# A change to a kernel

A Trainium2 kernel in Tile for eight cores. Each change is traced through the code before it is run; then its result is given, and at the end why.

## The inputs

From the reference program:

~~~python
kernel_name = 'mk_prb_d1_jaxref_r4_0970cb'
_drawn_inputs = setup_float32
def setup_float32(seed: int=0):
    np.random.seed(seed)
    _w = jnp.asarray
    def _L0_attn_setup():
        import jax, jax.numpy as jnp
        import numpy as np
        B, L, D = (2, 512, 256)
        H, HD = (16, 64)
        LD = 64
        key = jax.random.key(0)
        ks = jax.random.split(key, 6)
        s = lambda fan_in: 1.0 / np.sqrt(fan_in)
        x_bld = jax.random.normal(ks[0], (B, L, D), dtype=jnp.float32)
        Wq = jax.random.normal(ks[1], (D, H, HD), dtype=jnp.float32) * s(D)
        Wkv_down = jax.random.normal(ks[2], (D, LD), dtype=jnp.float32) * s(D)
        Wk_up = jax.random.normal(ks[3], (LD, H, HD), dtype=jnp.float32) * s(LD)
        Wv_up = jax.random.normal(ks[4], (LD, H, HD), dtype=jnp.float32) * s(LD)
        Wout = jax.random.normal(ks[5], (H, HD, D), dtype=jnp.float32) * s(H * HD)
        return {'x_bld': x_bld, 'Wq': Wq, 'Wkv_down': Wkv_down, 'Wk_up': Wk_up, 'Wv_up': Wv_up, 'Wout': Wout}
    _L0_attn_in = _L0_attn_setup()
    def _L0_ffn_setup():
        import jax, jax.numpy as jnp
        import numpy as np
        D_MODEL = 256
        key = jax.random.key(0)
        k_x, k_w, k_a1, k_a2 = jax.random.split(key, 4)
        x = jax.random.normal(k_x, (4, 512, D_MODEL), dtype=jnp.float32)
        weight = jax.random.normal(k_w, (D_MODEL, D_MODEL), dtype=jnp.float32) * 0.02
        aux_weight1 = jax.random.normal(k_a1, (D_MODEL, D_MODEL), dtype=jnp.float32) * 0.02
        aux_weight2 = jax.random.normal(k_a2, (D_MODEL, D_MODEL), dtype=jnp.float32) * 0.02
        bias = jnp.zeros((D_MODEL,), dtype=jnp.float32)
        return {'x': x, 'weight': weight, 'aux_weight1': aux_weight1, 'aux_weight2': aux_weight2, 'bias': bias}
    _L0_ffn_in = _L0_ffn_setup()
    _d = {'L0_attn_x_bld': _L0_attn_in['x_bld'], 'L0_attn_Wq': _L0_attn_in['Wq'], 'L0_attn_Wkv_down': _L0_attn_in['Wkv_down'], 'L0_attn_Wk_up': _L0_attn_in['Wk_up'], 'L0_attn_Wv_up': _L0_attn_in['Wv_up'], 'L0_attn_Wout': _L0_attn_in['Wout'], 'L0_ffn_weight': _L0_ffn_in['weight'], 'L0_ffn_aux_weight1': _L0_ffn_in['aux_weight1'], 'L0_ffn_aux_weight2': _L0_ffn_in['aux_weight2'], 'L0_ffn_bias': _L0_ffn_in['bias']}
    _x0 = _d['L0_attn_x_bld']
    _d['L0_attn_x_bld'] = jax.random.normal(jax.random.fold_in(jax.random.key(0), 1), (8, 1024, 256), dtype=_x0.dtype)
    del _x0
    return _d
def setup_float32(seed=0):
    import zlib
    import numpy as np
    out = dict(_drawn_inputs(seed))
    spreads = {'L0_ffn_bias': (0.0, 0.1)}
    factors = {}
    for name, (base, spread) in spreads.items():
        noise = np.random.default_rng([zlib.crc32(name.encode()), seed]).standard_normal(out[name].shape)
        drawn = base * np.exp(spread * noise) if base else spread * noise
        out[name] = jnp.asarray(drawn.astype(out[name].dtype))
    for name, factor in factors.items():
        out[name] = (out[name] * factor).astype(out[name].dtype)
    return out
def setup_inputs():
    return {k: jnp.asarray(v).astype(jnp.bfloat16) for k, v in setup_float32(0).items()}
~~~

## The kernel

This version passes the check below.

~~~python
import concourse.tile as tile
from concourse import bass, mybir
from concourse.libnrt import PhysicalAddress
from concourse.replica_groups import get_dma_mask_from_physical, logical_to_physical_core_id
BF = mybir.dt.bfloat16
F32 = mybir.dt.float32
ACT = mybir.ActivationFunctionType
ALU = mybir.AluOpType
ET = mybir.EngineType
NC = 4
ORDER = (3, 2, 1, 0)
LAST = ORDER[-1]
def input_shard_spec():
    return {"L0_attn_x_bld": (("core_a", "core_b", "hbm"), None, None)}
def kernel(tc, ins, outs):
    nc = tc.nc
    x = ins["L0_attn_x_bld"]
    out = outs[0]
    with (
        tc.sbuf_pool(name="const", bufs=1) as cp,
        tc.sbuf_pool(name="work", bufs=2) as wp,
        tc.sbuf_pool(name="pp", bufs=8) as pp,
        tc.psum_pool(name="ps", bufs=1) as sps,
        tc.psum_pool(name="po", bufs=1) as ops,
        tc.psum_pool(name="pm", bufs=1) as mps,
    ):
        msgs = [[2 * c, 2 * c + 1] for c in ORDER[:-1]] + [[2 * LAST], [2 * LAST + 1]]
        recv = [cp.tile([128, 8, len(m), 256], BF, name=f"recv{i}") for i, m in enumerate(msgs)]
        with tc.collective(replica_groups=[list(range(8))], shared_outs=[r[:] for r in recv], sems=NC + 1) as cc:
            with tc.manual_schedule(engines={ET.PE, ET.Activation, ET.DVE, ET.Pool}):
                body(tc, nc, cc, ins, x, out, recv, cp, wp, pp, sps, ops, mps)
def body(tc, nc, cc, ins, x, out, recv, cp, wp, pp, sps, ops, mps):
    warm = cp.tile([128, 512], BF, name="warm")
    nc.vector.memset(warm[:], 0.0)
    x_sb = cp.tile([128, 8, 256], BF, name="x_sb")
    xr = x[0].rearrange("(t p) d -> p t d", p=128)
    kw_sb = cp.tile([64, 1024], BF, name="kw_sb")
    wv_sb = cp.tile([64, 1024], BF, name="wv_sb")
    wq_sb = cp.tile([128, 2, 1024], BF, name="wq_sb")
    wqr = ins["L0_attn_Wq"].rearrange("(c p) h k -> p c (h k)", p=128)
    wd_sb = cp.tile([128, 2, 2, 64], BF, name="wd_sb")
    wdr = ins["L0_attn_Wkv_down"].rearrange("(c p) l -> p c l", p=128)
    wo_sb = cp.tile([128, 8, 256], BF, name="wo_sb")
    w1_sb = cp.tile([128, 2, 256], BF, name="w1_sb")
    w2_sb = cp.tile([128, 2, 256], BF, name="w2_sb")
    w3_sb = cp.tile([128, 2, 256], BF, name="w3_sb")
    bias_sb = cp.tile([128, 256], BF, name="bias_sb")
    ident = cp.tile([128, 128], BF, name="ident")
    def ld_x(i, eng):
        eng.dma_start(out=x_sb[:, 2 * i:2 * i + 2, :], in_=xr[:, 2 * i:2 * i + 2, :])
    ld_x(3, nc.sync)
    nc.scalar.dma_start(out=kw_sb[:], in_=ins["L0_attn_Wk_up"].rearrange("c h k -> c (h k)"))
    ld_x(0, nc.sync)
    nc.scalar.dma_start(out=wq_sb[:, :, 0:512], in_=wqr[:, :, 0:512])
    ld_x(1, nc.sync)
    nc.scalar.dma_start(out=wd_sb[:, :, 0, :], in_=wdr)
    ld_x(2, nc.sync)
    nc.sync.dma_start(out=wq_sb[:, :, 512:1024], in_=wqr[:, :, 512:1024])
    nc.sync.dma_start(out=wv_sb[:], in_=ins["L0_attn_Wv_up"].rearrange("c h k -> c (h k)"))
    nc.sync.dma_start(out=wo_sb[:], in_=ins["L0_attn_Wout"].rearrange("(j s) k o -> (s k) j o", s=2))
    nc.sync.dma_start(out=w1_sb[:], in_=ins["L0_ffn_weight"].rearrange("(c p) o -> p c o", p=128))
    nc.sync.dma_start(out=w2_sb[:], in_=ins["L0_ffn_aux_weight1"].rearrange("(c p) o -> p c o", p=128))
    nc.sync.dma_start(out=w3_sb[:], in_=ins["L0_ffn_aux_weight2"].rearrange("(c p) o -> p c o", p=128))
    nc.sync.dma_start(out=bias_sb[:], in_=ins["L0_ffn_bias"][None, :].to_broadcast([128, 256]))
    nhalf = cp.tile([128, 2], F32, name="nhalf")
    nc.gpsimd.memset(nhalf[:], -0.5)
    nc.gpsimd.memset(ident[:], 1.0)
    nc.gpsimd.affine_select(out=ident[:], in_=ident[:], pattern=[[-1, 128]], compare_op=ALU.is_equal,
                            fill=0.0, base=0, channel_multiplier=1)
    wkbd = cp.tile([128, 8, 128], BF, name="wkbd")
    wvbd = cp.tile([128, 8, 128], BF, name="wvbd")
    nc.vector.memset(wkbd[:], 0.0)
    nc.vector.memset(wvbd[:], 0.0)
    lat_aug = cp.tile([128, 8, 65], BF, name="lat_aug")
    nc.vector.memset(lat_aug[:, :, 64:65], 1.0)
    flip = [0]
    def stage(shape, dt):
        flip[0] += 1
        n = ("m", "s0", "o", "s1", "s2")[flip[0] % 5]
        return {"m": mps, "o": ops}.get(n, sps).tile(shape, dt, name=n)
    def stage2(shape, dt):
        flip[0] += 1
        return (mps, sps)[flip[0] % 2].tile(shape, dt, name=("m", "s2")[flip[0] % 2])
    def stage_m(shape, dt):
        return ops.tile(shape, dt, name="o")
    def misc(shape, dt):
        return mps.tile(shape, dt, name="m")
    st = cp.tile([128, 8, 6], F32, name="st")
    mv = cp.tile([128, 8, 2], F32, name="mv")
    rstd = cp.tile([128, 8, 1], F32, name="rstd")
    xn = cp.tile([128, 8, 256], BF, name="xn")
    xnT = cp.tile([128, 2, 1024], BF, name="xnT")
    def ln_stats(i):
        for t in (2 * i, 2 * i + 1):
            nc.vector.bn_stats(out=st[:, t, :], in_=x_sb[:, t, :])
            nc.vector.bn_aggr(out=mv[:, t, :], in_=st[:, t, :])
        t2 = slice(2 * i, 2 * i + 2)
        nc.gpsimd.tensor_scalar_add(rstd[:, t2, :], mv[:, t2, 1:2], 1e-5)
        nc.gpsimd.tensor_tensor(out=rstd[:, t2, :], in0=rstd[:, t2, :], in1=nhalf[:, :, None], op=ALU.pow)
    def ln_norm(i, eng):
        for t in (2 * i, 2 * i + 1):
            eng.tensor_scalar(out=xn[:, t, :], in0=x_sb[:, t, :], scalar1=mv[:, t, 0:1],
                              scalar2=rstd[:, t, :], op0=ALU.subtract, op1=ALU.mult)
    def evac(eng, out_, in_):
        if eng == "A":
            nc.scalar.copy(out=out_, in_=in_)
        else:
            nc.vector.tensor_copy(out=out_, in_=in_)
    def xn_t(i, alloc, eng):
        pt = alloc([128, 2, 2, 128], BF)
        for c in range(2):
            for k in range(2):
                nc.tensor.transpose(pt[:, c, k, :], xn[:, 2 * i + k, c * 128:(c + 1) * 128], ident[:])
        evac(eng, xnT[:, :, i * 256:(i + 1) * 256], pt[:].rearrange("p c k q -> p c (k q)"))
    wqT = cp.tile([128, 8, 2, 128], BF, name="wqT")
    wqk = cp.tile([128, 2, 8, 128], BF, name="wqk")
    wvo = cp.tile([128, 8, 256], BF, name="wvo")
    w12T = cp.tile([128, 2, 256], BF, name="w12T")
    w1T = cp.tile([128, 2, 256], BF, name="w1T")
    wf = cp.tile([128, 2, 256], BF, name="wf")
    xf = cp.tile([128, 8, 256], F32, name="xf")
    def kv_t(dst, src, alloc, engs):
        pt = alloc([128, 8, 64], BF)
        for j in range(8):
            nc.tensor.transpose(pt[:, j, :], src[:, j * 128:(j + 1) * 128], ident[0:64, 0:64])
        for a in range(2):
            for s in range(2):
                h = slice(s * 64, s * 64 + 64)
                evac(engs[a], dst[h, 4 * a:4 * a + 4, h], pt[h, 4 * a:4 * a + 4, :])
    def wq_t(jj, alloc, eng):
        pt = alloc([128, 2, 2, 128], BF)
        for k in range(2):
            for c in range(2):
                nc.tensor.transpose(pt[:, k, c, :], wq_sb[:, c, (2 * jj + k) * 128:(2 * jj + k + 1) * 128], ident[:])
        evac(eng, wqT[:, 2 * jj:2 * jj + 2].rearrange("p a b c -> p (a b c)"), pt[:].rearrange("p a b c -> p (a b c)"))
    def wqk_mm(half, c, alloc, eng):
        pw = alloc([128, 4, 128], F32)
        for i in range(4):
            j = 4 * half + i
            nc.tensor.matmul(pw[:, i, :], lhsT=wqT[:, j, c, :], rhs=wkbd[:, j, :], start=True, stop=True)
        evac(eng, wqk[:, c, 4 * half:4 * half + 4, :], pw[:])
    latT = cp.tile([128, 1024], BF, name="latT")
    def lat(i, alloc, engs):
        pl = alloc([128, 384], F32)
        q = slice(i * 256, i * 256 + 256)
        for c in range(2):
            nc.tensor.matmul(pl[:, 0:256], lhsT=wd_sb[:, c, :, :].rearrange("p a l -> p (a l)"),
                             rhs=xnT[:, c, q], start=(c == 0), stop=(c == 1))
        for k in range(2):
            t = 2 * i + k
            for c in range(2):
                nc.tensor.matmul(pl[:, 256 + 64 * k:320 + 64 * k], lhsT=xnT[:, c, t * 128:(t + 1) * 128],
                                 rhs=wd_sb[:, c, 0, :], start=(c == 0), stop=(c == 1))
        evac(engs[0], latT[:, q], pl[:, 0:256])
        evac(engs[1], lat_aug[:, 2 * i:2 * i + 2, 0:64], pl[:, 256:384].rearrange("p (a b) -> p a b", a=2))
    def wvo_mm(i, eng="D"):
        pw = misc([128, 2, 256], F32)
        for k in range(2):
            nc.tensor.matmul(pw[:, k, :], lhsT=wvbd[:, 2 * i + k, :], rhs=wo_sb[:, 2 * i + k, :], start=True, stop=True)
        evac(eng, wvo[:, 2 * i:2 * i + 2], pw[:])
    def w1_t():
        pt = misc([128, 2, 2, 128], BF)
        for c in range(2):
            for k in range(2):
                nc.tensor.transpose(pt[:, k, c, :], w1_sb[:, c, k * 128:(k + 1) * 128], ident[:])
        nc.vector.tensor_copy(out=w1T[:].rearrange("p a b -> p (a b)"), in_=pt[:].rearrange("p a b c -> p (a b c)"))
    def wf_mm(dst, lh, rh):
        pw = misc([128, 2, 256], F32)
        for m in range(2):
            for c in range(2):
                nc.tensor.matmul(pw[:, m, :], lhsT=lh[:, c, m * 128:(m + 1) * 128], rhs=rh[:, c, :],
                                 start=(c == 0), stop=(c == 1))
        nc.vector.tensor_copy(out=dst[:], in_=pw[:])
    hbs = {}
    def ffn_a(i):
        pf = misc([128, 2, 256], F32)
        for k in range(2):
            for c in range(2):
                t = 2 * i + k
                nc.tensor.matmul(pf[:, k, :], lhsT=xnT[:, c, t * 128:(t + 1) * 128], rhs=wf[:, c, :],
                                 start=(c == 0), stop=(c == 1))
        hbs[i] = wp.tile([128, 2, 256], F32, name="hb")
        nc.vector.tensor_add(hbs[i][:], pf[:], bias_sb[:, None, :].to_broadcast([128, 2, 256]))
    def ffn_b(i):
        nc.scalar.activation(out=hbs[i][:], in_=hbs[i][:], func=ACT.Tanh)
        nc.gpsimd.tensor_add(xf[:, 2 * i:2 * i + 2, :], hbs[i][:], x_sb[:, 2 * i:2 * i + 2, :])
    qT = cp.tile([128, NC, 8, 256], BF, name="qT")
    def qproj2(c, j, eng="D", alloc=misc):
        pq = alloc([128, 2, 256], F32)
        for i in range(2):
            for k in range(2):
                nc.tensor.matmul(pq[:, i, :], lhsT=wqk[:, k, j + i, :], rhs=xnT[:, k, c * 256:(c + 1) * 256],
                                 start=(k == 0), stop=(k == 1))
        evac(eng, qT[:, c, j:j + 2, :], pq[:])
    def qproj(c, j, pq):
        for k in range(2):
            nc.tensor.matmul(pq, lhsT=wqk[:, k, j, :], rhs=xnT[:, k, c * 256:(c + 1) * 256],
                             start=(k == 0), stop=(k == 1))
        return lambda: nc.vector.tensor_copy(out=qT[:, c, j, :], in_=pq)
    rall = cp.tile([128, NC, 8, 2, 2], F32, name="rall")
    outt = cp.tile([128, NC, 2, 256], BF, name="outt")
    ons = {c: cp.tile([128, 2, 8, 128], BF, name=f"on{c}") for c in range(NC)}
    oTs = {c: cp.tile([128, 8, 256], BF, name=f"oT{c}") for c in range(NC)}
    def y_half(c, qb):
        py = misc([128, 256], F32)
        for j in range(8):
            nc.tensor.matmul(py[:], lhsT=oTs[c][:, j, qb * 128:(qb + 1) * 128], rhs=wvo[:, j, :],
                             start=(j == 0), stop=(j == 7))
        nc.vector.tensor_add(outt[:, c, qb], py[:], xf[:, 2 * c + qb, :])
    def send(ci, c, tt):
        lo, hi = tt[0] - 2 * c, tt[-1] - 2 * c + 1
        for arm in tc.SwitchCoreId([ET.Pool, ET.SP], n=128):
            me = arm.logical % 8
            base = arm.logical - me
            dst = logical_to_physical_core_id(base, arm.node_id_4)
            dpa = PhysicalAddress.from_phys(dst, node_id=arm.node_id_4)
            if me == 0:
                orr = out.rearrange("b (t p) d -> p b t d", p=128)
                nc.sync.dma_start(out=orr[:, 0, tt[0]:tt[-1] + 1, :], in_=outt[:, c, lo:hi])
            else:
                mask = get_dma_mask_from_physical(arm.pa.phys, dst)
                cc.remote_dma(recv[ci][:, me], outt[:, c, lo:hi], remote_sem=cc.sems[ci],
                              pid=dpa.pnc, routing_id=dpa.rid, dma_engine_mask=mask)
    def receive(ci, tt, engs):
        for arm in tc.SwitchCoreId([ET.Pool, ET.SP, ET.Activation], n=128):
            me = arm.logical % 8
            base = arm.logical - me
            dst = logical_to_physical_core_id(base, arm.node_id_4)
            if me == 0:
                cc.wait_entry_barrier(synchronizes=[recv[ci][:]])
                inc = 0
                for r in range(1, 8):
                    p = logical_to_physical_core_id(base + r, arm.node_id_4)
                    inc += bin(get_dma_mask_from_physical(p, dst)).count("1")
                cc.wait_inc(cc.sems[ci], inc, acquire=[recv[ci][:]])
                orr = out.rearrange("b (t p) d -> p b t d", p=128)
                for i, t in enumerate(tt):
                    engs[i].dma_start(out=orr[:, 1:8, t, :], in_=recv[ci][:, 1:8, i, :])
    sflip = [0]
    def s_part(c, j, g):
        sflip[0] += 1
        n = sflip[0] % (2 if c == LAST else 3)
        sp = sps.tile([128, 2, 512], F32, name=f"s{n}")
        pt = pp.tile([128, 2, 512], BF, name="pt")
        if g < c:
            blocks = [(2 * g, 0, 0), (2 * g + 1, 256, 0)]
            w = 512
        else:
            blocks = [(2 * c, 0, 0), (2 * c + 1, 256, 128)]
            w = 384
        for kb, col, q0 in blocks:
            for s in range(2):
                h = slice(s * 64, s * 64 + 64)
                nc.tensor.matmul(sp[:, s, col:col + 256 - q0], lhsT=latT[h, kb * 128:(kb + 1) * 128],
                                 rhs=qT[h, c, j, q0:256], start=True, stop=True)
        nc.scalar.activation(out=pt[:, :, 0:w], in_=sp[:, :, 0:w], func=ACT.Exp, scale=0.125)
        if g == c:
            v = pt[:].rearrange("p s (b q) -> p s b q", b=2)[:, :, :, 0:128]
            nc.gpsimd.affine_select(out=v, in_=v, pattern=[[0, 2], [0, 2], [1, 128]], compare_op=ALU.is_ge,
                                    fill=0.0, base=0, channel_multiplier=-1)
        return pt, blocks
    pos = {}
    seen = {}
    def pv_part(c, j, pt, blocks):
        first = (c, j) not in pos
        if first:
            pos[c, j] = (misc if c == LAST and j % 2 else stage_m)([128, 2, 2, 65], F32)
            seen[c, j] = 0
        po = pos[c, j]
        for kb, col, q0 in blocks:
            for qb in range(q0 // 128, 2):
                for s in range(2):
                    o = col + qb * 128 - q0
                    nc.tensor.matmul(po[:, qb, s, :], lhsT=pt[:, s, o:o + 128], rhs=lat_aug[:, kb, :],
                                     start=first, stop=True, skip_group_check=True)
                    first = False
        seen[c, j] += 1
        if seen[c, j] == c + 1:
            nc.vector.reciprocal(out=rall[:, c, j], in_=po[:, :, :, 64])
            nc.vector.tensor_mul(ons[c][:, :, j, :].rearrange("p b (s k) -> p b s k", s=2), po[:, :, :, 0:64],
                                 rall[:, c, j][:, :, :, None].to_broadcast([128, 2, 2, 64]))
            return True
        return False
    def tr(items, extra=()):
        pt = misc([128, 2, 2, 256], BF)
        for i, (c, j) in enumerate(items):
            for qb in range(2):
                nc.tensor.transpose(pt[:, 0, i, qb * 128:(qb + 1) * 128], ons[c][:, qb, j, :], ident[:])
        ev = [f(pt[:, 1].bitcast(F32).rearrange("p a b -> p (a b)")) for f in extra]
        for i, (c, j) in enumerate(items):
            nc.vector.tensor_copy(out=oTs[c][:, j, :], in_=pt[:, 0, i, :])
        for e in ev:
            e()
    ws = sps.tile([128, 2, 512], F32, name="s2")
    for _ in range(6):
        nc.tensor.matmul(ws[:, 0, :], lhsT=warm[:, 0:128], rhs=warm[:], start=True, stop=True)
    def dummy(n):
        pd = mps.tile([128, 256], F32, name="m")
        for _ in range(n):
            nc.tensor.matmul(pd[:], lhsT=warm[:, 0:128], rhs=warm[:, 0:256], start=True, stop=True)
    ln_stats(3)
    kv_t(wkbd, kw_sb, stage, "AA")
    wq_t(0, stage, "A")
    wq_t(1, stage, "A")
    ln_stats(0)
    nc.gpsimd.tensor_copy(out=wd_sb[:, :, 1, :], in_=wd_sb[:, :, 0, :])
    ln_norm(3, nc.vector)
    xn_t(3, stage, "A")
    ln_stats(1)
    wqk_mm(0, 0, stage, "A")
    wqk_mm(0, 1, stage, "A")
    ln_norm(0, nc.vector)
    xn_t(0, stage, "A")
    ln_stats(2)
    lat(3, stage, "DD")
    qproj2(3, 0, "A", stage)
    ln_norm(1, nc.vector)
    lat(0, stage, "DD")
    xn_t(1, stage, "A")
    ln_norm(2, nc.vector)
    G = []
    for c in ORDER:
        for j in range(8):
            G += [(c, j, g) for g in [c] + list(range(c))]
    B = [G[i:i + 2] for i in range(0, len(G), 2)]
    nb = len(B)
    start = {c: min(b for b in range(nb) if any(g[0] == c for g in B[b])) for c in ORDER}
    fill = {}
    def L(f, *a):
        return lambda *b: f(*a, *b)
    PRE, MID, POST = 0, 1, 2
    ext = {}
    def put(b, pos, f):
        fill.setdefault((b, pos), []).append(f)
    def place(slots, fs):
        n = len(slots)
        for i, f in enumerate(fs):
            put(*slots[(i * n) // len(fs)], f)
    c1, c2, c3 = (start[c] for c in ORDER[1:])
    put(0, POST, L(lat, 1, misc, "DD"))
    put(0, POST, L(xn_t, 2, stage_m, "D"))
    put(0, POST, L(lat, 2, misc, "DD"))
    put(0, POST, L(wq_t, 2, stage_m, "D"))
    put(1, PRE, L(wq_t, 3, misc, "D"))
    put(1, PRE, L(qproj2, 3, 2, "D", stage_m))
    put(1, POST, L(wqk_mm, 1, 0, misc, "D"))
    put(2, PRE, L(wqk_mm, 1, 1, misc, "D"))
    put(3, POST, L(qproj2, 3, 4))
    put(4, PRE, L(qproj2, 3, 6))
    for k in range(NC - 1):
        for j in range(8):
            ext[ORDER[k], j] = L(qproj, ORDER[k + 1], j)
    place([(b, PRE) for b in range(6, c1 + 1, 2)][:6],
          [L(kv_t, wvbd, wv_sb, misc, "DD"), L(w1_t), L(wvo_mm, 0), L(wf_mm, w12T, w2_sb, w1T), L(wvo_mm, 1),
           L(wf_mm, wf, w12T, w3_sb)])
    sl = [(c1, PRE)]
    for b in range(c1, c2, 3):
        sl += [(b + 1, POST), (b + 2, MID)]
    place(sl, [L(wvo_mm, 2), L(wvo_mm, 3), L(ffn_a, 3), L(ffn_a, 2), L(y_half, 3, 0), L(y_half, 3, 1),
               L(ffn_a, 1), L(ffn_a, 0)])
    for i, d in ((3, 4), (2, 6), (1, 11), (0, 13)):
        put(c1 + d, POST, L(ffn_b, i))
    put(c2 + 2, POST, L(y_half, 2, 0))
    put(c2 + 4, POST, L(y_half, 2, 1))
    put(c3 + 2, MID, L(y_half, 1, 0))
    put(c3 + 3, MID, L(y_half, 1, 1))
    for k, b in ((0, c2), (1, c2 + 7), (2, c3 + 4)):
        c = ORDER[k]
        put(b, POST, L(send, k, c, (2 * c, 2 * c + 1)))
    for k, b in ((0, c2 + 3), (1, c3 + 3), (2, c3 + 5)):
        c = ORDER[k]
        put(b, POST, L(receive, k, (2 * c, 2 * c + 1), (nc.sync, nc.sync)))
    ylast = {}
    def tail_tile():
        if 0 not in ylast:
            ylast[0] = sps.tile([128, 2, 512], F32, name="s2")
        return ylast[0]
    def y_last(j):
        py = tail_tile()[:, 0, :].rearrange("p (b d) -> p b d", b=2)
        for qb in range(2):
            nc.tensor.matmul(py[:, qb, :], lhsT=oTs[LAST][:, j, qb * 128:(qb + 1) * 128], rhs=wvo[:, j, :],
                             start=(j == 0 and qb == 0), stop=(j == 7), skip_group_check=True)
    tsl = [0]
    def tr_last(items):
        pt = tail_tile()[:, 1, :].bitcast(BF)
        for (c, j) in items:
            o = 256 * (tsl[0] % 4)
            tsl[0] += 1
            for qb in range(2):
                nc.tensor.transpose(pt[:, o + qb * 128:o + (qb + 1) * 128], ons[c][:, qb, j, :], ident[:])
            nc.vector.tensor_copy(out=oTs[c][:, j, :], in_=pt[:, o:o + 256])
    pend = {}
    done, older, ys = [], [], []
    b = 0
    while b < nb or pend or done or older or ys:
        if b < nb:
            pend[b] = [(g, s_part(*g)) for g in B[b]]
        pv = sorted(pend.pop(b - 1, []), key=lambda z: (z[0][1], z[0][2] == z[0][0]))
        if b > nb:
            older, done = older + done, []
        last = older and older[0][0] == LAST
        if older and not last:
            tr(older, [ext[d] for d in older if d in ext])
        for j in ys:
            y_last(j)
        ys = []
        for f in fill.pop((b, PRE), []):
            f()
        new = []
        for i in range(2):
            if i < len(pv):
                (g, (pt, blocks)) = pv[i]
                if pv_part(g[0], g[1], pt, blocks):
                    new.append(g[:2])
            if i == 0:
                if last:
                    tr_last(older)
                    ys = [j for (c, j) in older]
                for f in fill.pop((b, MID), []):
                    f()
        done, older = new, done
        for f in fill.pop((b, POST), []):
            f()
        b += 1
    assert not fill, fill
    c = LAST
    for qb in range(2):
        nc.vector.tensor_add(outt[:, c, qb], tail_tile()[:, 0, 256 * qb:256 * qb + 256], xf[:, 2 * c + qb, :])
        send(NC - 1 + qb, c, (2 * c + qb,))
    receive(NC - 1, (2 * c,), (nc.sync,))
    receive(NC, (2 * c + 1,), (nc.scalar,))
~~~

## The check

Each version is built for the chip and then run in the instruction-level simulator with its race detector on. The run must end, and the outputs must be finite and agree with the reference within bounds. A version can fail by a data race, a semaphore race, a deadlock, NaN or inf, wrong values, a read of memory that it has not written, or a refusal by the build. The simulator fills memory that was never written with NaN and refuses most reads of bytes that still belong to an earlier tile. Tile gives a tile its slot at its first write; tiles of one tag take their slots in the order in which the code first writes them, while other ready work may be reordered; a deadlock over slots is found when the kernel is built.

## Change 1, to the kernel above

~~~diff
--- before.py
+++ after.py
@@ -19,7 +19,7 @@
     with (
         tc.sbuf_pool(name="const", bufs=1) as cp,
         tc.sbuf_pool(name="work", bufs=2) as wp,
-        tc.sbuf_pool(name="pp", bufs=8) as pp,
+        tc.sbuf_pool(name="pp", bufs=12) as pp,
         tc.psum_pool(name="ps", bufs=1) as sps,
         tc.psum_pool(name="po", bufs=1) as ops,
         tc.psum_pool(name="pm", bufs=1) as mps,
@@ -78,13 +78,9 @@
         flip[0] += 1
         n = ("m", "s0", "o", "s1", "s2")[flip[0] % 5]
         return {"m": mps, "o": ops}.get(n, sps).tile(shape, dt, name=n)
-    def stage2(shape, dt):
-        flip[0] += 1
-        return (mps, sps)[flip[0] % 2].tile(shape, dt, name=("m", "s2")[flip[0] % 2])
-    def stage_m(shape, dt):
-        return ops.tile(shape, dt, name="o")
+    bank = ["m"]
     def misc(shape, dt):
-        return mps.tile(shape, dt, name="m")
+        return {"m": mps, "o": ops}[bank[0]].tile(shape, dt, name=bank[0])
     st = cp.tile([128, 8, 6], F32, name="st")
     mv = cp.tile([128, 8, 2], F32, name="mv")
     rstd = cp.tile([128, 8, 1], F32, name="rstd")
@@ -179,24 +175,19 @@
                 t = 2 * i + k
                 nc.tensor.matmul(pf[:, k, :], lhsT=xnT[:, c, t * 128:(t + 1) * 128], rhs=wf[:, c, :],
                                  start=(c == 0), stop=(c == 1))
-        hbs[i] = wp.tile([128, 2, 256], F32, name="hb")
+        hbs[i] = cp.tile([128, 2, 256], F32, name=f"hb{i}")
         nc.vector.tensor_add(hbs[i][:], pf[:], bias_sb[:, None, :].to_broadcast([128, 2, 256]))
     def ffn_b(i):
         nc.scalar.activation(out=hbs[i][:], in_=hbs[i][:], func=ACT.Tanh)
         nc.gpsimd.tensor_add(xf[:, 2 * i:2 * i + 2, :], hbs[i][:], x_sb[:, 2 * i:2 * i + 2, :])
     qT = cp.tile([128, NC, 8, 256], BF, name="qT")
-    def qproj2(c, j, eng="D", alloc=misc):
+    def qproj(c, j, eng="D", alloc=misc):
         pq = alloc([128, 2, 256], F32)
         for i in range(2):
             for k in range(2):
                 nc.tensor.matmul(pq[:, i, :], lhsT=wqk[:, k, j + i, :], rhs=xnT[:, k, c * 256:(c + 1) * 256],
                                  start=(k == 0), stop=(k == 1))
         evac(eng, qT[:, c, j:j + 2, :], pq[:])
-    def qproj(c, j, pq):
-        for k in range(2):
-            nc.tensor.matmul(pq, lhsT=wqk[:, k, j, :], rhs=xnT[:, k, c * 256:(c + 1) * 256],
-                             start=(k == 0), stop=(k == 1))
-        return lambda: nc.vector.tensor_copy(out=qT[:, c, j, :], in_=pq)
     rall = cp.tile([128, NC, 8, 2, 2], F32, name="rall")
     outt = cp.tile([128, NC, 2, 256], BF, name="outt")
     ons = {c: cp.tile([128, 2, 8, 128], BF, name=f"on{c}") for c in range(NC)}
@@ -236,10 +227,7 @@
                 orr = out.rearrange("b (t p) d -> p b t d", p=128)
                 for i, t in enumerate(tt):
                     engs[i].dma_start(out=orr[:, 1:8, t, :], in_=recv[ci][:, 1:8, i, :])
-    sflip = [0]
-    def s_part(c, j, g):
-        sflip[0] += 1
-        n = sflip[0] % (2 if c == LAST else 3)
+    def s_part(c, j, g, n):
         sp = sps.tile([128, 2, 512], F32, name=f"s{n}")
         pt = pp.tile([128, 2, 512], BF, name="pt")
         if g < c:
@@ -264,7 +252,7 @@
     def pv_part(c, j, pt, blocks):
         first = (c, j) not in pos
         if first:
-            pos[c, j] = (misc if c == LAST and j % 2 else stage_m)([128, 2, 2, 65], F32)
+            pos[c, j] = misc([128, 2, 2, 65], F32)
             seen[c, j] = 0
         po = pos[c, j]
         for kb, col, q0 in blocks:
@@ -281,16 +269,11 @@
                                  rall[:, c, j][:, :, :, None].to_broadcast([128, 2, 2, 64]))
             return True
         return False
-    def tr(items, extra=()):
-        pt = misc([128, 2, 2, 256], BF)
-        for i, (c, j) in enumerate(items):
-            for qb in range(2):
-                nc.tensor.transpose(pt[:, 0, i, qb * 128:(qb + 1) * 128], ons[c][:, qb, j, :], ident[:])
-        ev = [f(pt[:, 1].bitcast(F32).rearrange("p a b -> p (a b)")) for f in extra]
-        for i, (c, j) in enumerate(items):
-            nc.vector.tensor_copy(out=oTs[c][:, j, :], in_=pt[:, 0, i, :])
-        for e in ev:
-            e()
+    def tr(c, j):
+        pt = misc([128, 256], BF)
+        for qb in range(2):
+            nc.tensor.transpose(pt[:, qb * 128:(qb + 1) * 128], ons[c][:, qb, j, :], ident[:])
+        nc.vector.tensor_copy(out=oTs[c][:, j, :], in_=pt[:])
     ws = sps.tile([128, 2, 512], F32, name="s2")
     for _ in range(6):
         nc.tensor.matmul(ws[:, 0, :], lhsT=warm[:, 0:128], rhs=warm[:], start=True, stop=True)
@@ -313,63 +296,11 @@
     xn_t(0, stage, "A")
     ln_stats(2)
     lat(3, stage, "DD")
-    qproj2(3, 0, "A", stage)
+    qproj(3, 0, "A", stage)
     ln_norm(1, nc.vector)
     lat(0, stage, "DD")
     xn_t(1, stage, "A")
     ln_norm(2, nc.vector)
-    G = []
-    for c in ORDER:
-        for j in range(8):
-            G += [(c, j, g) for g in [c] + list(range(c))]
-    B = [G[i:i + 2] for i in range(0, len(G), 2)]
-    nb = len(B)
-    start = {c: min(b for b in range(nb) if any(g[0] == c for g in B[b])) for c in ORDER}
-    fill = {}
-    def L(f, *a):
-        return lambda *b: f(*a, *b)
-    PRE, MID, POST = 0, 1, 2
-    ext = {}
-    def put(b, pos, f):
-        fill.setdefault((b, pos), []).append(f)
-    def place(slots, fs):
-        n = len(slots)
-        for i, f in enumerate(fs):
-            put(*slots[(i * n) // len(fs)], f)
-    c1, c2, c3 = (start[c] for c in ORDER[1:])
-    put(0, POST, L(lat, 1, misc, "DD"))
-    put(0, POST, L(xn_t, 2, stage_m, "D"))
-    put(0, POST, L(lat, 2, misc, "DD"))
-    put(0, POST, L(wq_t, 2, stage_m, "D"))
-    put(1, PRE, L(wq_t, 3, misc, "D"))
-    put(1, PRE, L(qproj2, 3, 2, "D", stage_m))
-    put(1, POST, L(wqk_mm, 1, 0, misc, "D"))
-    put(2, PRE, L(wqk_mm, 1, 1, misc, "D"))
-    put(3, POST, L(qproj2, 3, 4))
-    put(4, PRE, L(qproj2, 3, 6))
-    for k in range(NC - 1):
-        for j in range(8):
-            ext[ORDER[k], j] = L(qproj, ORDER[k + 1], j)
-    place([(b, PRE) for b in range(6, c1 + 1, 2)][:6],
-          [L(kv_t, wvbd, wv_sb, misc, "DD"), L(w1_t), L(wvo_mm, 0), L(wf_mm, w12T, w2_sb, w1T), L(wvo_mm, 1),
-           L(wf_mm, wf, w12T, w3_sb)])
-    sl = [(c1, PRE)]
-    for b in range(c1, c2, 3):
-        sl += [(b + 1, POST), (b + 2, MID)]
-    place(sl, [L(wvo_mm, 2), L(wvo_mm, 3), L(ffn_a, 3), L(ffn_a, 2), L(y_half, 3, 0), L(y_half, 3, 1),
-               L(ffn_a, 1), L(ffn_a, 0)])
-    for i, d in ((3, 4), (2, 6), (1, 11), (0, 13)):
-        put(c1 + d, POST, L(ffn_b, i))
-    put(c2 + 2, POST, L(y_half, 2, 0))
-    put(c2 + 4, POST, L(y_half, 2, 1))
-    put(c3 + 2, MID, L(y_half, 1, 0))
-    put(c3 + 3, MID, L(y_half, 1, 1))
-    for k, b in ((0, c2), (1, c2 + 7), (2, c3 + 4)):
-        c = ORDER[k]
-        put(b, POST, L(send, k, c, (2 * c, 2 * c + 1)))
-    for k, b in ((0, c2 + 3), (1, c3 + 3), (2, c3 + 5)):
-        c = ORDER[k]
-        put(b, POST, L(receive, k, (2 * c, 2 * c + 1), (nc.sync, nc.sync)))
     ylast = {}
     def tail_tile():
         if 0 not in ylast:
@@ -389,40 +320,177 @@
             for qb in range(2):
                 nc.tensor.transpose(pt[:, o + qb * 128:o + (qb + 1) * 128], ons[c][:, qb, j, :], ident[:])
             nc.vector.tensor_copy(out=oTs[c][:, j, :], in_=pt[:, o:o + 256])
-    pend = {}
-    done, older, ys = [], [], []
-    b = 0
-    while b < nb or pend or done or older or ys:
-        if b < nb:
-            pend[b] = [(g, s_part(*g)) for g in B[b]]
-        pv = sorted(pend.pop(b - 1, []), key=lambda z: (z[0][1], z[0][2] == z[0][0]))
-        if b > nb:
-            older, done = older + done, []
-        last = older and older[0][0] == LAST
-        if older and not last:
-            tr(older, [ext[d] for d in older if d in ext])
-        for j in ys:
-            y_last(j)
-        ys = []
-        for f in fill.pop((b, PRE), []):
-            f()
-        new = []
-        for i in range(2):
-            if i < len(pv):
-                (g, (pt, blocks)) = pv[i]
-                if pv_part(g[0], g[1], pt, blocks):
-                    new.append(g[:2])
-            if i == 0:
-                if last:
-                    tr_last(older)
-                    ys = [j for (c, j) in older]
-                for f in fill.pop((b, MID), []):
-                    f()
-        done, older = new, done
-        for f in fill.pop((b, POST), []):
-            f()
-        b += 1
-    assert not fill, fill
+    G = []
+    for c in ORDER:
+        for j in range(8):
+            G += [(c, j, g) for g in [c] + list(range(c))]
+    B = [G[i:i + 2] for i in range(0, len(G), 2)]
+    nb = len(B)
+    start = {c: min(b for b in range(nb) if any(g[0] == c for g in B[b])) for c in ORDER}
+    X2PE, PE2X, SW, COL = 0.16, 0.20, 0.217, 0.000513
+    T = {"pe": 9.2, "A": 9.2, "D": 9.8, "Pool": 9.2}
+    rdy = {("q", ORDER[0], 0): 9.2, ("q", ORDER[0], 1): 9.2, ("lat", 3): 9.2, ("lat", 0): 9.8, "xn1": 9.8, "xn3": 9.0,
+           "xn0": 9.0, "wq0": 9.0, "wo": 10.0, "w1": 10.5}
+    free = {"o": 9.2, "m": 9.2, 0: 9.2, 1: 9.2, 2: 9.2}
+    fillers = []
+    def F(name, cols, f, deps, evs, outs, deadline=99):
+        fillers.append(dict(name=name, cost=cols * COL, f=f, deps=deps, evs=evs, outs=outs, dl=deadline))
+    def L(f, *a):
+        return lambda: f(*a)
+    def q_fill(c, j, dl):
+        F(f"q{c}{j}", 1024, L(qproj, c, j), [f"xn{c}", "wqk%d" % (j // 4)] if j >= 4 else [f"xn{c}"], [("D", 0.6)],
+          [("q", c, j), ("q", c, j + 1)], dl)
+    def lat_fill(i):
+        F(f"lat{i}", 768, L(lat, i, misc, "DD"), [f"xn{i}"], [("D", 0.331), ("D", 0.2)], [("lat", i)], 0)
+    c1, c2, c3 = (start[c] for c in ORDER[1:])
+    lat_fill(1)
+    F("xn2", 512, L(xn_t, 2, misc, "D"), [], [("D", 0.331)], ["xn2"], 0)
+    lat_fill(2)
+    F("wqt2", 512, L(wq_t, 2, misc, "D"), [], [("D", 0.331)], ["wqt2"], 2)
+    q_fill(ORDER[0], 2, 2)
+    F("wqt3", 512, L(wq_t, 3, misc, "D"), [], [("D", 0.331)], ["wqt3"], 3)
+    F("wqk10", 512, L(wqk_mm, 1, 0, misc, "D"), ["wqt2", "wqt3"], [("D", 0.598)], ["wqk10"], 4)
+    F("wqk11", 512, L(wqk_mm, 1, 1, misc, "D"), ["wqt2", "wqt3"], [("D", 0.598)], ["wqk1"], 5)
+    q_fill(ORDER[0], 4, 6)
+    q_fill(ORDER[0], 6, 8)
+    F("kvt", 1300, L(kv_t, wvbd, wv_sb, misc, "DD"), ["wo"], [("D", 0.8)], ["wvbd"], 12)
+    F("w1t", 512, L(w1_t), ["w1"], [("D", 0.331)], ["w1T"])
+    F("wvo0", 512, L(wvo_mm, 0), ["wvbd"], [("D", 0.598)], ["wvo0"])
+    F("w12", 1024, L(wf_mm, w12T, w2_sb, w1T), ["w1T"], [("D", 0.598)], ["w12"])
+    F("wvo1", 512, L(wvo_mm, 1), ["wvbd"], [("D", 0.598)], ["wvo1"])
+    F("wf", 1024, L(wf_mm, wf, w12T, w3_sb), ["w12"], [("D", 0.598)], ["wf"])
+    F("wvo2", 512, L(wvo_mm, 2), ["wvbd"], [("D", 0.598)], ["wvo2"])
+    F("wvo3", 512, L(wvo_mm, 3), ["wvbd"], [("D", 0.598)], ["wvo"])
+    for k, j in enumerate((0, 2, 4, 6)):
+        q_fill(ORDER[1], j, c1 + k)
+    for i in ORDER:
+        F(f"ffn{i}", 1024, L(ffn_a, i), ["wf", f"xn{i}"], [("D", 0.598)], [("hb", i)])
+    for n in range(1, NC):
+        if n > 1:
+            for k, j in enumerate((0, 2, 4, 6)):
+                q_fill(ORDER[n], j, start[ORDER[n]] - 3 + k)
+        c = ORDER[n - 1]
+        for qb in range(2):
+            F(f"y{c}{qb}", 2048, L(y_half, c, qb), ["wvo", ("xf", c)] + [("oT", c, j) for j in range(8)],
+              [("D", 0.335)], [("y", c, qb)], start[ORDER[n]] + 4 if n < NC - 1 else 99)
+    def run_evs(pe_end, evs, outs):
+        t = pe_end
+        for e, us in evs:
+            T[e] = max(T[e], pe_end + PE2X) + us
+            t = max(t, T[e])
+        for o in outs:
+            rdy[o] = t
+        return t
+    pvq, nextS = [], 0
+    trq, yq = [], []
+    hbq = list(ORDER)
+    sendq = [(k, ORDER[k]) for k in range(NC - 1)]
+    recvq = []
+    left = {}
+    def housekeeping():
+        if hbq:
+            i = hbq[0]
+            if ("hb", i) in rdy and rdy["hb", i] + 0.3 <= T["A"]:
+                hbq.pop(0)
+                ffn_b(i)
+                T["A"] += 0.52
+                T["Pool"] = max(T["Pool"], T["A"] + 0.18) + 1.1
+                rdy["xf", i] = T["Pool"]
+        if sendq:
+            k, c = sendq[0]
+            if all(("y", c, qb) in rdy and rdy["y", c, qb] + 0.3 <= T["pe"] for qb in range(2)):
+                sendq.pop(0)
+                send(k, c, (2 * c, 2 * c + 1))
+                recvq.append((T["pe"] + 4.5, k, c))
+        if recvq and recvq[0][0] <= T["pe"]:
+            _, k, c = recvq.pop(0)
+            receive(k, (2 * c, 2 * c + 1), (nc.sync, nc.sync))
+    while nextS < nb or pvq or trq or yq or fillers:
+        housekeeping()
+        pe = T["pe"]
+        cand = []
+        if nextS < nb and len(pvq) < 7:
+            gs = B[nextS]
+            need = [("q", g[0], g[1]) for g in gs] + [("lat", g[2]) for g in gs]
+            slots = [0, 1] if gs[0][0] == LAST else [0, 1, 2]
+            slots = sorted(slots, key=lambda n: free[n])[:len(gs)]
+            if all(n in rdy for n in need):
+                st = max([pe] + [rdy[n] + X2PE for n in need] + [free[slots[0]] + X2PE, free[slots[-1]] + X2PE - 0.37])
+                cand.append((st - 0.35, 0, st, "S", slots))
+        bk = min(("o", "m"), key=lambda n: free[n])
+        bt = free[bk] + X2PE
+        if pvq:
+            g, pt, blocks, ready = pvq[0]
+            st = max(pe, ready + X2PE, bt if g[:2] not in pos else 0)
+            cand.append((st - (1.0 if len(pvq) > 3 else 0.3), 1, st, "PV", None))
+        if trq:
+            c, j = trq[0]
+            st = max(pe, rdy["on", c, j] + X2PE, bt if c != LAST else 0)
+            cand.append((st - (0.3 if c == LAST else 0.1), 2, st, "T", None))
+        if yq and "wvo" in rdy:
+            st = max(pe, rdy["oT", LAST, yq[0]] + X2PE, (free[2] + X2PE) if 0 not in ylast else 0)
+            cand.append((st - 0.05, 3, st, "Y", None))
+        for f in fillers:
+            if all(d in rdy for d in f["deps"]):
+                st = max([pe, bt] + [rdy[d] + X2PE for d in f["deps"]])
+                bonus = 1.5 if f["dl"] <= nextS else 0.0
+                cand.append((st - bonus, 4, st, "F", f))
+                break
+        if not cand:
+            raise RuntimeError("scheduler is stuck")
+        _, _, st, kind, arg = min(cand, key=lambda z: z[:3])
+        if kind == "S":
+            t = st + SW / 2
+            for g, n in zip(gs, arg):
+                pt, blocks = s_part(*g, n)
+                diag = g[2] == g[0]
+                t = max(t, free[n] + X2PE) + (0.197 if diag else 0.262)
+                T["A"] = max(T["A"], t + PE2X) + (0.691 if diag else 0.904)
+                free[n] = T["A"]
+                ready = T["A"]
+                if diag:
+                    T["Pool"] = max(T["Pool"], T["A"] + 0.18) + 0.58
+                    ready = T["Pool"]
+                pvq.append((g, pt, blocks, ready))
+            pvq.sort(key=lambda z: (ORDER.index(z[0][0]), z[0][1], z[0][2] == z[0][0]))
+            T["pe"] = t + SW / 2
+            nextS += 1
+        elif kind == "PV":
+            g, pt, blocks, ready = pvq.pop(0)
+            if g[:2] not in pos:
+                bank[0] = bk
+                left[g[:2]] = bk
+                free[bk] = 1e9
+            T["pe"] = st + (0.2 if g[2] == g[0] else 0.266)
+            if pv_part(g[0], g[1], pt, blocks):
+                t = run_evs(T["pe"], [("D", 0.22), ("D", 0.335)], [("on",) + g[:2]])
+                free[left[g[:2]]] = t
+                trq.append(g[:2])
+        elif kind == "T":
+            c, j = trq.pop(0)
+            T["pe"] = st + 0.132
+            if c == LAST:
+                tr_last([(c, j)])
+                yq.append(j)
+            else:
+                bank[0] = bk
+                tr(c, j)
+            t = run_evs(T["pe"], [("D", 0.198)], [("oT", c, j)])
+            if c != LAST:
+                free[bk] = t
+        elif kind == "Y":
+            y_last(yq.pop(0))
+            T["pe"] = st + 0.263
+        else:
+            fillers.remove(arg)
+            bank[0] = bk
+            arg["f"]()
+            T["pe"] = st + arg["cost"]
+            free[bk] = run_evs(T["pe"], arg["evs"], arg["outs"])
+    while sendq or recvq or hbq:
+        T["pe"] += 1.0
+        T["A"] = max(T["A"], T["pe"])
+        housekeeping()
     c = LAST
     for qb in range(2):
         nc.vector.tensor_add(outt[:, c, qb], tail_tile()[:, 0, 256 * qb:256 * qb + 256], xf[:, 2 * c + qb, :])
~~~

### Trace

1. Hunks in order.
 - `pp` goes from 8 to 12 slots of 2 KiB.
 - `stage2` and `stage_m` go; `misc` picks tag "m" or "o" through `bank[0]`.
 - `hb` moves from `wp` to four `cp` tiles.
 - `qproj2` becomes `qproj`, and the old `qproj` goes.
 - `s_part` takes its slot `n` as an argument.
 - `pv_part` allocates `po` through `misc`.
 - `tr` handles one (c, j) in a `[128, 256]` BF tile.
 - The fixed `put`/`fill` table becomes a greedy loop over estimated times, with a list `fillers`, queues `pvq`, `trq`, `yq`, and `housekeeping` for tanh, send and receive.

2. Space. `pp` grows 8 KiB and `hb` 4 KiB net. The const tiles add to about 143 KiB including 32 KiB of `recv`; with 8 of `hb`, 24 of `pp` and `warm` the sum is near 176 KiB. The Trainium skill's SBUF page leaves about 208 KiB usable. PSUM: s0, s1, s2 are `[128, 2, 512]` F32, 2 banks each, plus one each for "o" and "m": 8. The largest tile now routed to either tag is `[128, 2, 256]` F32, 2 KiB, one bank. It fits.

3. Names. Does the loop's `st = max(...)` break `ln_stats`, which closes over the tile `st`? All four `ln_stats` calls come before the first rebinding, so the tile is what they use. `out`, `pp`, `ops`, `x` and `lat` are not rebound in `body`. Removed names `stage2`, `stage_m`, `qproj2`, `ext` and `put` have no remaining caller. `qproj(3, 0, "A", stage)` matches the new signature.

4. Batches. Parts per c = 3, 2, 1, 0 number 32, 24, 16, 8, so pairs number 16, 12, 8, 4: `nb` = 40 and c1, c2, c3 = 16, 28, 36. No pair crosses a c boundary, so `gs[0][0] == LAST` gives the right slot list for both members.

5. First trips. Pair 0 is (3,0,3), (3,0,0): needs q(3,0), lat 3 and lat 0, all emitted and in `rdy`. Pair 1 is (3,0,1), (3,0,2): lat 1 and lat 2 are missing, so S is no candidate until fillers `lat1`, `xn2`, `lat2` run. `lat1` depends on "xn1", present, and `xn2` has no dependency, with `ln_norm(2)` emitted earlier. Each filler appends its outputs only after its code was emitted.

6. Can a filler read bytes not yet written in program order? q with j = 4, 6 needs "wqk1", set by `wqk11`, whose list predecessor `wqk10` has the same deps and is taken first. j = 0, 2 read half 0, emitted before the loop. `wvo3` sets "wvo" after `wvo0` to `wvo2`, again same deps and earlier in the list. `ffn` needs "wf", which follows "w12" and "w1T". `y_half` needs "wvo", ("xf", c) set after `ffn_b`, and eight ("oT", c, j) set after `tr`. Writers precede readers.

7. Could `raise RuntimeError("scheduler is stuck")` be reached? `y` fillers wait for `xf`, which waits for `rdy["hb", i] + 0.3 <= T["A"]`, and `T["A"]` moves with S and tanh. By the model, c = 3 costs ACT about 27 µs against PE 8 × 2.55 = 20.4, and c = 2 another 20. Fillers through the four `ffn` cost about 11 µs of PE, so they fit well before the 65 µs of exponentials end. `xf` for 3, 2, 1 exists long before the `y` of c = 1 needs it. `hb` 0 is needed by no filler and is drained at the latest by the trailing `while`. A sticking state is not found.

8. Two open accumulators in "o" and "m" would leave no bank for other work. `pvq.sort` orders by c, j, diagonal last, and S emits G in order. For c = 2, pair 1 is (2,0,1), (2,1,2): when (2,1,2) enters, every part of (2,0) is already queued ahead. So (c, j) finishes before (c, j+1) opens; one bank at most has `free[bk] = 1e9`, and `bk` is the other for `tr` and fillers. The bank comes back at `free[left[g[:2]]] = t` after the normalising multiply was emitted. No allocation on an open bank is placed ahead of its own release.

9. Slots of `pp`. `len(pvq) < 7` admits S with at most 6 waiting, so 8 after it. A diagonal waits behind at most 3 later parts of its group; strict rotation would span about 11 at most, within 12. Each exp therefore finds a slot whose reader is earlier in PE order.

10. Accumulation bits. The first matmul has `start=first`, later ones none, in four disjoint column sets of one bank. The Trainium skill's PSUM page says a first matmul clears the bank's bits and an unset column is overwritten, so whichever part comes first, each column starts fresh. Nothing else is written in that bank while it is open. `rall` and the multiply run when `seen` reaches c + 1, after all parts were emitted.

11. Tail tile. The first `tr_last` comes after a LAST part was processed, so all S with slot 2 are emitted; later S use [0, 1]. Its two halves are different banks. `yq` is filled in j order 0 to 7, so `start=(j == 0 and qb == 0)` is first and the qb = 1 columns overwrite. `tr_last` reuses a 256-column window after four items, with the copy of the old one emitted directly after its transposes and tracked on the same tile.

12. `tr` writes 256 BF columns and copies exactly these to `oTs[c][:, j, :]`. `s_part` reads and writes the same columns as before: 512 or 384.

13. Sends and receives. `send(k)` is emitted after both `y` halves of c; `receive(k)` enters `recvq` only then. Each k keeps its own `cc.sems[k]` and `recv[k]`, each sent once per core with the same mask sum. Does core 0's blocking wait stop a sender? The other cores' sends depend on their own `outt`, not on that wait. The trailing loop empties `sendq`, `recvq` and `hbq` before the final adds, so `xf` of c = 0 is written first. The internals of `cc` are left out.

14. Pool `work` now holds no tile; nothing printed makes an empty pool an error, and it holds no slots.

15. Forecast: no fault was met. The riskiest new access is `po` alternating between "o" and "m" among fillers; it is closed by `free[bk] = 1e9` with the in-order `pvq`. Remaining doubt lies in the greedy loop's untraced middle and the empty pool. The version should pass.

Verdict before the run: it passes the check (chance of passing: 86 in 100).

### Result

The version passed the check.

## Why change 1 passed

A near version deadlocked:

~~~text
concourse.bass_interp.DeadlockException: Deadlock detected!
Tile hb_1394 (needed by I-1395, InstTensorTensor from kernel.py::179) is waiting for a slot of tag 'hb' (without tag= or offset=, a tile's tag is its name) of pool 'work' (bufs=2); all of that tag's slots are held by hb_1376, hb_1387.
Tile o_1403 (needed by I-1404, InstMatmult from kernel.py::188) is waiting for a slot of tag 'o' (without tag= or offset=, a tile's tag is its name) of pool 'po' (bufs=1); all of that tag's slots are held by o_1389.
If the tiles on a line above must be live at the same time, raise bufs= for their tag or give some of them another tag.
[cut]
~~~

From that version to this one:

~~~diff
--- before.py
+++ after.py
@@ -20,5 +20,5 @@
         tc.sbuf_pool(name="const", bufs=1) as cp,
         tc.sbuf_pool(name="work", bufs=2) as wp,
-        tc.sbuf_pool(name="pp", bufs=8) as pp,
+        tc.sbuf_pool(name="pp", bufs=12) as pp,
         tc.psum_pool(name="ps", bufs=1) as sps,
         tc.psum_pool(name="po", bufs=1) as ops,
@@ -176,5 +176,5 @@
                 nc.tensor.matmul(pf[:, k, :], lhsT=xnT[:, c, t * 128:(t + 1) * 128], rhs=wf[:, c, :],
                                  start=(c == 0), stop=(c == 1))
-        hbs[i] = wp.tile([128, 2, 256], F32, name="hb")
+        hbs[i] = cp.tile([128, 2, 256], F32, name=f"hb{i}")
         nc.vector.tensor_add(hbs[i][:], pf[:], bias_sb[:, None, :].to_broadcast([128, 2, 256]))
     def ffn_b(i):
@@ -410,5 +410,5 @@
         pe = T["pe"]
         cand = []
-        if nextS < nb:
+        if nextS < nb and len(pvq) < 7:
             gs = B[nextS]
             need = [("q", g[0], g[1]) for g in gs] + [("lat", g[2]) for g in gs]
@@ -423,5 +423,5 @@
             g, pt, blocks, ready = pvq[0]
             st = max(pe, ready + X2PE, bt if g[:2] not in pos else 0)
-            cand.append((st - 0.15, 1, st, "PV", None))
+            cand.append((st - (1.0 if len(pvq) > 3 else 0.3), 1, st, "PV", None))
         if trq:
             c, j = trq[0]
~~~

The easiest place to break is `hb`. The greedy loop may emit `ffn_a` once its dependencies are in `rdy`, when it is the first such filler and wins the trip. `housekeeping` emits at most one `ffn_b` per trip, and only when `rdy["hb", i] + 0.3 <= T["A"]`. Nothing in the loop keeps the open `hb` tiles below the four that are made.

In the near version `hb` had two slots, and the message shows the result: hb_1394 waits while hb_1376 and hb_1387 hold both. DVE's add I-1395 therefore stalls. PE's matmul I-1404 waits for `o`, held by o_1389, likely the `pf` that I-1395 reads. An `hb` is released only after the Pool add in `ffn_b`, which reads it after the tanh; that tanh likely stands on Activation behind exponentials whose scores PE has not produced, which closes the cycle. The message is cut, so that last link is not printed.

Here `hbs[i] = cp.tile([128, 2, 256], F32, name=f"hb{i}")` gives each of the four tiles its own tag, so no `hb` write waits for a slot. The deciding rule, that a tile waits while its tag's slots are all held, is in the message.

The kernel before the change kept two slots safe by fixed placement: `ffn_b` of 3 and 2 precede `ffn_a` of 1 and 0, so at most two were open.

For `pt`, `len(pvq) < 7` leaves at most 8 queued against 12 slots. The repair changed this bound, the slots of `pp` and the `PV` bonus together with `hb`; whether 8 slots and no bound would hang alone is not run.

On a chip. No chip run of this version is shown, and a pass in the simulator leaves that open.

The trace in hindsight. Steps 8 and 9 hold: one open accumulator at a time, and at most 8 queued `pt` tiles against 12 slots. The slot hazard on `hb` was never put as a question; steps 1 and 2 only recorded the move and its 4 KiB.

Step 13 is false in "core 0's blocking wait": `cc.wait_inc` here executes nothing, and later accesses of `recv[ci]` wait. It is also false in "each sent once per core": seven cores send remotely, while core 0 writes `out` locally.

Step 7 rested on the time model without running every trip, and step 14 on a guess about an empty pool. The result settles both doubts named in step 15.

To carry over. When a fixed emission table becomes a greedy loop, compare for each tag the most tiles that can be open, between first write and last emitted access, with its `bufs`, since the old placement may have been the only limit.
